# A change to a kernel

A Trainium2 kernel in raw Bass. Each change is traced through the code before it is run; then its result is given, and at the end why.

## The inputs

From the reference program:

~~~python
kernel_name = 'mk_adaln_attn_ffn_d2_seqx_r4_dc7b98'
~~~

The reference program's inputs, by name, type and shape:

~~~text
x: float32 [2, 1024, 256]
condB_tauraws: float32 [2]
cond_256: float32 [2, 64]
condB_bn2: float32 [2]
cond_1024: float32 [2, 256]
itok_B_0_2: int32 [2]
condB_zX: float32 [2]
condB_zY: float32 [2]
condB_zR: float32 [2]
itok_B_0_7: int32 [2]
L0_cond_tau_ctx: float32 []
L0_cond_Wg: float32 [256, 512]
L0_cond_bg: float32 [256]
L0_cond_Wn1: float32 [64, 256]
L0_cond_bn1: float32 [64]
L0_cond_Wsoma: float32 [256, 256]
L0_cond_bsoma: float32 [256]
L0_cond_Wtemp: float32 [256, 256]
L0_cond_btemp: float32 [256]
L0_cond_Wout: float32 [256, 256]
L0_cond_gamma: float32 [256]
L0_cond_beta: float32 [256]
L0_attn_ln1_w: float32 [256]
L0_attn_ln1_b: float32 [256]
L0_attn_in_proj_w: float32 [1160, 256]
L0_attn_conv_w: float32 [640, 4]
L0_attn_conv_b: float32 [640]
L0_attn_dt_bias: float32 [8]
L0_attn_A_log: float32 [8]
L0_attn_D: float32 [8]
L0_attn_norm_w: float32 [512]
L0_attn_out_proj_w: float32 [256, 512]
L0_attn_ln2_w: float32 [256]
L0_attn_ln2_b: float32 [256]
L0_attn_mlp_w1: float32 [1024, 256]
L0_attn_mlp_b1: float32 [1024]
L0_attn_mlp_w2: float32 [256, 1024]
L0_attn_mlp_b2: float32 [256]
L0_cond2_W1: float32 [256, 64]
L0_cond2_b1: float32 [64]
L0_cond2_v: float32 [64]
L0_ffn_keys: float32 [16, 256]
L0_ffn_w1: float32 [16, 1024, 256]
L0_ffn_b1: float32 [16, 1024]
L0_ffn_w2: float32 [16, 256, 1024]
L0_ffn_b2: float32 [16, 256]
L0_ffn_rw: float32 [16, 256]
L0_ffn_rb: float32 [16]
L1_attn_Wq: float32 [256, 256]
L1_attn_Wk: float32 [256, 256]
L1_attn_Wv: float32 [256, 256]
L1_attn_Wo: float32 [256, 256]
L1_attn_lambda_q1: float32 [32]
L1_attn_lambda_k1: float32 [32]
L1_attn_lambda_q2: float32 [32]
L1_attn_lambda_k2: float32 [32]
L1_attn_gamma: float32 [64]
L1_cond2_weight: float32 [8, 256, 256]
L1_cond2_bias: float32 [8, 256]
L1_ffn_wg: float32 [256, 8]
L1_ffn_w1: float32 [8, 256, 1024]
L1_ffn_b1: float32 [8, 1024]
L1_ffn_w2: float32 [8, 1024, 256]
L1_ffn_b2: float32 [8, 256]
~~~

## The kernel

This version passes the check below. Parts that the changes do not touch are left out, as marked.

~~~python
from contextlib import ExitStack
import numpy as np
import concourse.bass as bass
from concourse import mybir
F32 = mybir.dt.float32
I32 = mybir.dt.int32
U32 = mybir.dt.uint32
BF16 = mybir.dt.bfloat16
F32R = mybir.dt.float32r
ALU = mybir.AluOpType
ACT = mybir.ActivationFunctionType
AX = mybir.AxisListType
B, T, E = 2, 1024, 256
N = B * T
P = 128
NT = N // P
TB = T // P
EB = E // P
W = 512
# ... lines 20 to 23 left out
FF = 1024
FB = FF // P
E0, TOPK = 16, 4
# ... lines 27 to 38 left out
def offsets(table):
    at, out = 0, {}
# ... lines 41 to 46 left out
CONST_AT, NCONST = offsets(CONSTS)
def shape_constants():
    c = np.zeros((P, NCONST), np.float32)
    k = np.arange(P)
    def put(name, a):
        at, n = CONST_AT[name]
# ... lines 53 to 76 left out
def cond_phase(nc, k):
    ps, c = k.ps, k.col
    with ExitStack() as ctx:
        def sb(name, shape, dt=F32):
            return ctx.enter_context(nc.sbuf_tensor(name, shape, dt))
# ... lines 82 to 100 left out
        def _(sp):
# ... lines 102 to 112 left out
            sp.dma_start(k.X[:, :, 0:E], k.d["x"].rearrange("(i p) e -> p i e", p=P)).then_inc(k.s_x, 16)
# ... lines 114 to 118 left out
            sp.dma_start(k.b2a[:, :], k.d["b2a"]).then_inc(k.s_wB, 16)
# ... lines 120 to 124 left out
        def _(pe):
# ... lines 126 to 160 left out
            for i in range(NT):
# ... lines 162 to 165 left out
                for j in range(EB):
                    last = nc.tensor.matmul(ps[:, g % 8, h * E:(h + 1) * E], somT[:, j, i * P:(i + 1) * P],
                                            k.wout[:, j, :], start=(h == 0 and j == 0), stop=(j == EB - 1),
                                            skip_group_check=True)
# ... lines 170 to 198 left out
        def _(dve):
            then = chain(k, dve, "dve")
            nc.vector.memset(k.eps[:, :], EPS).then_inc(k.c_init, 1)
            nc.vector.memset(k.X[:, :, E:E + 1], 1.0).then_inc(k.c_init, 1)
# ... lines 203 to 209 left out
            for d in range(2):
                nc.vector.tensor_tensor(bw[:, :, d], bl[:, :, d], tmp[:, 6:8], ALU.subtract).then_inc(k.c_bdiff, 1)
            dve.wait_ge(k.s_wA, 16 * 5)
            for d in range(2):
                nc.vector.tensor_scalar(w2b[:, d, :], k.const("ones")[0:HID], c("wn2", d)[0:HID], None,
                                        ALU.mult).then_inc(k.c_w2b, 1)
# ... lines 216 to 258 left out
            for i in range(NT):
                g, h = OUT + i // 2, i % 2
                nc.vector.tensor_scalar(k.res0[:, i, :], ps[:, g % 8, h * E:(h + 1) * E], mv[:, i, 0:1],
                                        rstd[:, i:i + 1], ALU.subtract, ALU.mult).then_inc(k.c_norm, 1)
# ... lines 263 to 277 left out
            for i in range(NT):
                nc.vector.tensor_scalar(k.hn[:, i, :], k.res0[:, i, :], mv[:, i, 0:1], rstd[:, i:i + 1],
                                        ALU.subtract, ALU.mult).then_inc(k.c_hn, 1)
# ... lines 281 to 291 left out
def chain(k, eng, name):
    sem, count = k.chains[name]
    def then(ins):
        count[0] += 1
        ins.then_inc(sem, 1)
        eng.wait_ge(sem, count[0])
    return then
def transpose_phase(nc, k, src, dst, wname, bname, s, loads=None):
    with nc.Block() as block:
# ... lines 301 to 310 left out
        def evacuate(eng, which):
            for g in range(which, NW * EB, 2):
                w, f = g // EB, g % EB
                eng.wait_ge(s["mm"], g + 1)
# ... lines 315 to 333 left out
def inproj_phase(nc, k):
    ps = k.ps
    with ExitStack() as ctx:
        def sb(name, shape, dt=F32):
            return ctx.enter_context(nc.sbuf_tensor(name, shape, dt))
# ... lines 339 to 344 left out
        def _(pe):
# ... lines 346 to 363 left out
            nc.tensor.matmul(ps[0:DS, DT, P:2 * P], k.const("ones", 0, DS), k.dtA[:, :], start=False, stop=True,
                             skip_group_check=True).then_inc(k.i_cs, 1)
        @block.scalar
        def _(act):
            then = chain(k, act, "act")
            nc.scalar.activation(k.expA[:, :], k.row("alog", 0, NH), ACT.Exp).then_inc(k.i_expA, 1)
            for g in range(CB * NW):
# ... lines 371 to 378 left out
                at = 3 + (w % 2) * W
# ... lines 380 to 431 left out
def ssd_phase(nc, k):
    ps = k.ps
    Z, XT, BC, SEG, YD, YO, S = 0, 1, 2, 3, 5, 6, 7
    with ExitStack() as ctx:
        def sb(name, shape, dt=F32):
            return ctx.enter_context(nc.sbuf_tensor(name, shape, dt))
# ... lines 438 to 461 left out
        def _(pe):
            def prepare(i):
                tok = slice(i * P, (i + 1) * P)
                if i:
                    pe.wait_ge(k.m_xst, i)
                for f in range(4):
                    last = nc.tensor.transpose(ps[:, XT, f * P:(f + 1) * P], k.post[:, f, tok], k.const("ident"))
                last.then_inc(k.m_xt, 1)
                if i:
                    pe.wait_ge(k.m_bcu, 2 * i)
                nc.tensor.transpose(ps[:, BC, 0:DS], k.post[0:DS, 4, tok], k.const("ident", 0, DS)[0:DS, :])
                nc.tensor.matmul(ps[:, BC, P:2 * P], k.post[0:DS, 4, tok], k.CT[:, tok], start=True,
                                 stop=True).then_inc(k.m_bc, 1)
                pe.wait_ge(k.m_G, i + 1)
                if i:
                    pe.wait_ge(k.m_E, i)
                for q in range(NH):
                    last = nc.tensor.matmul(ps[:, SEG + q // 4, (q % 4) * P:(q % 4 + 1) * P], G[:, i % 2, q, :],
                                            k.const("le"), start=(q % 4 == 0), stop=True, skip_group_check=True)
                last.then_inc(k.m_seg, 1)
                if i:
                    pe.wait_ge(k.m_sz, i)
                for j in range(EB):
                    last = nc.tensor.matmul(ps[:, Z, :], k.hT[:, j, tok], k.win[:, j, 0:DI], start=(j == 0),
                                            stop=(j == EB - 1))
                last.then_inc(k.m_z, 1)
            def combine(i):
# ... lines 489 to 493 left out
                for q in range(NH):
                    last = nc.tensor.matmul(ps[:, YD, q * HD:(q + 1) * HD], M[:, i % 2, q, :],
                                            xdt[:, i % 2, q * HD:(q + 1) * HD], start=(q == 0), stop=True,
                                            skip_group_check=True)
# ... lines 498 to 516 left out
        def _(act):
# ... lines 518 to 521 left out
            for i in range(NT):
# ... lines 523 to 526 left out
                nc.scalar.copy(xst[:, i % 2, :], ps[:, XT, :]).then_inc(k.m_xst, 1)
# ... lines 528 to 571 left out
        def _(dve):
            then = chain(k, dve, "dve")
            def prepare(i):
                dve.wait_ge(k.m_bc, i + 1)
                if i >= 2:
                    dve.wait_ge(k.m_S, i - 1 - (i - 1) // TB)
                nc.vector.tensor_copy(Bt[:, i % 2, :], ps[:, BC, 0:DS]).then_inc(k.m_bcu, 1)
                if i:
                    dve.wait_ge(k.m_M, i)
                nc.vector.tensor_tensor(cbm[:, :], ps[:, BC, P:2 * P], k.const("le"), ALU.mult).then_inc(k.m_bcu, 1)
                dve.wait_ge(k.m_bcu, 2 * i + 2)
                dve.wait_ge(k.m_E, i + 1)
                if i >= 2:
                    dve.wait_ge(k.m_yd, i - 1)
                nc.vector.tensor_tensor(M[:, i % 2, :, :], Ex[:, :, :],
                                        cbm[:, :].unsqueeze(1).to_broadcast([P, NH, P]), ALU.mult).then_inc(k.m_M, 1)
                dve.wait_ge(k.m_tz, i + 1)
                nc.vector.scalar_tensor_tensor(sz[:, i % 2, :], sz[:, i % 2, :], 1.0, ps[:, Z, :], ALU.add,
                                               ALU.mult).then_inc(k.m_sz, 1)
# ... lines 591 to 621 left out
def outproj_phase(nc, k):
    ps = k.ps
    with ExitStack() as ctx:
        def sb(name, shape, dt=F32):
            return ctx.enter_context(nc.sbuf_tensor(name, shape, dt))
# ... lines 627 to 630 left out
        TR, OUT = 0, 4
# ... lines 632 to 690 left out
def load_mlp(k):
    def loads(sp):
# ... lines 693 to 695 left out
def mlp_phase(nc, k):
    ps = k.ps
    with ExitStack() as ctx:
        def parts(name, shape):
            return [ctx.enter_context(nc.sbuf_tensor(name + part, shape, F32R)) for part in "hl"]
        w1, w2 = parts("mw1_", [P, EB, FF]), parts("mw2_", [P, FB, E])
        hTp = parts("mhT_", [P, EB, N])
        hidp = parts("mhid_", [P, FB, W])
# ... lines 704 to 733 left out
        def _(act):
            act.wait_ge(k.s_mw, 16)
            nc.scalar.copy(w1[0][:, :, :], k.mw1[:, :, :]).then_inc(k.p_wh, 1)
            act.wait_ge(k.s_mw2, 16)
            nc.scalar.copy(w2[0][:, :, :], k.mw2[:, :, :]).then_inc(k.p_wh, 1)
# ... lines 739 to 745 left out
        def _(pool):
            for n, (parts_, whole) in enumerate(((w1, k.mw1), (w2, k.mw2))):
                pool.wait_ge(k.p_wh, n + 1)
                nc.gpsimd.tensor_tensor(parts_[1][:, :, :], whole[:, :, :], parts_[0][:, :, :],
                                        ALU.subtract).then_inc(k.p_w, 1)
        @block.vector
        def _(dve):
            for w in range(NW):
# ... lines 754 to 757 left out
                nc.vector.tensor_tensor(lo, x, hi, ALU.subtract).then_inc(k.p_in, 1)
            for w in range(NW):
                if w:
                    dve.wait_ge(k.p_down, 4 * w)
                for f in range(FB):
                    g = w * FB + f
                    dve.wait_ge(k.p_act, g + 1)
                    nc.vector.tensor_copy(hidp[0][:, f, :], hid[:, f, :]).then_inc(k.p_hi, 1)
                    dve.wait_ge(k.p_hi, g + 1)
                    nc.vector.tensor_tensor(hidp[1][:, f, :], hid[:, f, :], hidp[0][:, f, :],
                                            ALU.subtract).then_inc(k.p_lo, 1)
# ... lines 769 to 773 left out
def pool_phase(nc, k):
    ps = k.ps
    A, ROW, MISC, UU = 0, 2, 4, 5
    PO = (6, 7, 0, 1)
    with ExitStack() as ctx:
        def sb(name, shape, dt=F32):
            return ctx.enter_context(nc.sbuf_tensor(name, shape, dt))
# ... lines 781 to 789 left out
        it = sb("it", [P, B], I32)
# ... lines 791 to 846 left out
        def _(act):
# ... lines 848 to 852 left out
            for w in range(NW):
                act.wait_ge(k.q_row, w + 1)
                nc.scalar.copy(srow[:, w * W:(w + 1) * W], ps[:, ROW + w % 2, :]).then_inc(k.q_srow, 1)
# ... lines 856 to 864 left out
        def _(dve):
            then = chain(k, dve, "dve")
            nc.vector.tensor_scalar(vb[:, :], k.const("ones")[0:HID], k.col("c2v", 0)[0:HID], None,
                                    ALU.mult).then_inc(k.q_vb, 1)
# ... lines 869 to 884 left out
            for b in range(B):
                dve.wait_ge(k.q_srow, 2 * (b + 1))
                s = srow[:, b * T:(b + 1) * T]
                then(nc.vector.tensor_reduce(mx[:, :], s.rearrange("p (c t) -> p c t", c=TB), AX.X, ALU.max))
                nc.vector.tensor_tensor(ex[:, b, :], scol[:, b * TB:(b + 1) * TB], mx[:, :],
                                        ALU.subtract).then_inc(k.q_ex, 1)
                then(nc.vector.tensor_tensor(mxd[:, :], mx[0:8, :], k.const("ident", 0, 8)[0:8], ALU.mult))
                then(nc.vector.tensor_reduce(mxc[:, b:b + 1], mxd[:, :], AX.X, ALU.add))
                dve.wait_ge(k.q_exp, b + 1)
                nc.vector.tensor_tensor(e8[:, b, :, :], k.const("delta8", 0, 64).rearrange("p (c q) -> p c q", c=8),
# ... lines 895 to 900 left out
                blend(pen[:, :], (k.const("penp"), k.const("pens"), k.const("penc")), b)
                pb = k.const("penb", 0, 24)[0:8].rearrange("p (q c) -> p q c", q=3)
# ... lines 903 to 909 left out
                then(nc.vector.tensor_scalar(srev[:, 0:TB], k.const("cntp", 0, TB), -1.0, T + 1.0, ALU.mult, ALU.add))
                then(nc.vector.tensor_scalar(srev[:, TB:2 * TB], k.const("cntp", 0, TB), 0.0, T - 1.0, ALU.mult,
                                             ALU.add))
                blend(cb, (k.const("cntp", 0, TB), srev[:, 0:TB], srev[:, TB:2 * TB]), b)
# ... lines 914 to 917 left out
                then(nc.vector.tensor_tensor(den[:, i:i + 1], ps[:, PO[i % 4], E:E + 1], cnt[:, i:i + 1], ALU.mult))
                then(nc.vector.reciprocal(den[:, i:i + 1], den[:, i:i + 1]))
                nc.vector.tensor_scalar(pool_rows[:, i, :], ps[:, PO[i % 4], 0:E], den[:, i:i + 1], None,
                                        ALU.mult).then_inc(k.q_out, 1)
JT = dict(sel=0, n=17, base=33, free=49, pairs=66, blk=82)
JOB = 256
# ... lines 924 to 930 stand in the diff
        k2 = sb("k2", [P, EB, E0])
        G = sb("Gr", [P, EB, E0])
        rb = sb("rbk", [P, E0])
        lg = sb("lg", [P, NT, E0])
        v8 = sb("v8", [P, NT, 8])
        i8 = sb("i8", [P, NT, 8], U32)
# ... lines 937 to 941 left out
        a = sb("act", [1, E0, NB])
        rk = sb("rk", [1, E0, NB])
        nj = sb("nj", [1, 6, E0])
        big = sb("big", [1, E0 * NB * NB])
        lst = sb("lst", [1, E0, NB])
        perm = sb("perm", [1, E0, E0])
        jf = sb("jf", [1, JT["blk"] + E0 * NB])
        block = ctx.enter_context(nc.Block())
        @block.tensor
        def _(pe):
            pe.wait_ge(k.r_k2, 1)
            for j in range(EB):
                last = nc.tensor.matmul(ps[:, KK, 0:E0], k.const("ones"), k2[:, j, :], start=(j == 0),
# ... lines 955 to 957 left out
            for i in range(NT):
                for j in range(EB):
                    last = nc.tensor.matmul(ps[:, LG, i * E0:(i + 1) * E0], k.hT[:, j, i * P:(i + 1) * P], G[:, j, :],
                                            start=(i == 0 and j == 0), stop=(j == EB - 1), skip_group_check=True)
            last.then_inc(k.r_lg, 1)
            pe.wait_ge(k.r_wd, 1)
            nc.tensor.matmul(ps[:, CNT, 0:NT * E0], k.const("ones"), k.wE[:, :, :].rearrange("p e i -> p (e i)"),
                             start=True, stop=True).then_inc(k.r_cnt, 1)
            for g in range(NW):
                for t in range(4):
# ... lines 968 to 973 stand in the diff
            nc.scalar.activation(w4[:, :, :], w4[:, :, :], ACT.Exp).then_inc(k.r_exp, 1)
# ... lines 975 to 980 stand in the diff
            load_first_mixture(sp, k, 0, 0)
        @block.gpsimd
        def _(pool):
            for j in range(EB):
                nc.gpsimd.tensor_copy(k.hTh[:, j, :], k.hT[:, j, :]).then_inc(k.r_hi, 1)
            pool.wait_ge(k.r_lg, 1)
            for j in range(EB):
                pool.wait_ge(k.r_hi, j + 1)
                nc.gpsimd.tensor_tensor(k.hTl[:, j, :], k.hT[:, j, :], k.hTh[:, j, :], ALU.subtract)
        @block.vector
        def _(dve):
# ... lines 992 to 996 left out
            then(nc.vector.tensor_tensor(rb[:, :], k.row("rb", 0, E0), ps[:, KK, 0:E0], ALU.subtract))
            dve.wait_ge(k.r_lg, 1)
            then(nc.vector.tensor_tensor(lg[:, :, :], ps[:, LG, 0:NT * E0].rearrange("p (i e) -> p i e", e=E0),
# ... lines 1000 to 1005 left out
            nc.vector.tensor_tensor(w4[:, :, :], v8[:, :, 0:TOPK], v8[:, :, 0:1].to_broadcast([P, NT, TOPK]),
                                    ALU.subtract).then_inc(k.r_v, 1)
# ... lines 1008 to 1010 left out
            then(nc.vector.tensor_reduce(den[:, :], w4[:, :, :], AX.X, ALU.add))
# ... lines 1012 to 1015 left out
            for q in range(TOPK):
                wide = lambda ap: ap.to_broadcast([P, NT, E0])
                then(nc.vector.tensor_tensor(oh[:, :, :], k.const("iota", 0, E0).unsqueeze(1).to_broadcast([P, NT, E0]),
# ... lines 1019 to 1023 left out
            sums = ps[0:1, CNT, 0:NT * E0].rearrange("p (e b t) -> p e b t", e=E0, b=NB)
            then(nc.vector.tensor_reduce(a[:, :, :], sums, AX.X, ALU.add))
            then(nc.vector.tensor_scalar(a[:, :, :], a[:, :, :], 0.0, None, ALU.is_gt))
            then(nc.vector.tensor_reduce(nj[:, 0, :], a[:, :, :], AX.X, ALU.add))
# ... lines 1028 to 1040 left out
            def permute(out, values):
                then(nc.vector.tensor_tensor(pick, pm, values.to_broadcast([1, E0, E0]), ALU.mult))
                then(nc.vector.tensor_reduce(out, pick, AX.X, ALU.add))
            permute(jf[:, JT["sel"]:JT["sel"] + E0], iota.unsqueeze(1))
            then(nc.vector.memset(jf[:, JT["sel"] + E0:JT["n"]], 0.0))
            nc.vector.tensor_copy(k.jobs[:, 0:JT["n"]], jf[:, 0:JT["n"]]).then_inc(k.r_sel, 1)
            permute(jf[:, JT["n"]:JT["n"] + E0], nj[:, 0:1, :])
            then(nc.vector.memset(rk[:, :, 0:1], 0.0))
            for q in range(1, NB):
                then(nc.vector.tensor_tensor(rk[:, :, q:q + 1], rk[:, :, q - 1:q], a[:, :, q - 1:q], ALU.add))
            eq = big[:, 0:E0 * NB * NB].rearrange("p (e r b) -> p e r b", e=E0, r=NB)
            then(nc.vector.tensor_tensor(a[:, :, :], a[:, :, :], iota[:, 0:NB].unsqueeze(1).to_broadcast([1, E0, NB]),
                                         ALU.mult))
            for e in range(E0):
                then(nc.vector.tensor_tensor(eq[:, e], rk[:, e:e + 1, :].to_broadcast([1, NB, NB]),
                                             iota[:, 0:NB].unsqueeze(2).to_broadcast([1, NB, NB]), ALU.is_equal))
                then(nc.vector.tensor_tensor(eq[:, e], eq[:, e], a[:, e:e + 1, :].to_broadcast([1, NB, NB]), ALU.mult))
            then(nc.vector.tensor_reduce(lst[:, :, :], eq, AX.X, ALU.add))
            for q in range(NB):
                permute(jf[:, JT["blk"] + q:JT["blk"] + E0 * NB:NB], lst[:, :, q].unsqueeze(1))
# ... lines 1061 to 1063 left out
            then(nc.vector.tensor_reduce(jf[:, JT["pairs"]:JT["pairs"] + 1], nj[:, 3, 0:E0 // 2], AX.X, ALU.add))
# ... lines 1065 to 1068 left out
            then(nc.vector.tensor_tensor(jb, jb, jn, ALU.subtract))
            then(nc.vector.memset(jf[:, JT["free"]:JT["free"] + 2], 0.0))
            then(nc.vector.tensor_copy(jf[:, JT["free"] + 2:JT["free"] + E0 + 1], jf[:, JT["base"] + 1:JT["base"] + E0]))
            nc.vector.tensor_copy(k.jobs[:, JT["n"]:], jf[:, JT["n"]:])
def product3(nc, out, lhs, rhs, start, stop, **kw):
    for n, (a, b) in enumerate(((0, 0), (0, 1), (1, 0))):
        last = nc.tensor.matmul(out, lhs[a], rhs[b], start=(start and n == 0), stop=(stop and n == 2), **kw)
    return last
def job_entry(eng, k, name, at, limit):
    return eng.value_load(k.jobs[0:1, bass.ds(at + JT[name], 1)], min_val=0, max_val=limit)
def load_first_mixture(sp, k, s, q):
    e = job_entry(sp, k, "sel", s, E0 - 1)
    sp.dma_start(k.w1s[q][:, :, :], k.d["ew1"][bass.ds(e, 1)].squeeze(0)).then_inc(k.s_e[q], 16)
    sp.dma_start(k.w2s[q][:, :, :], k.d["ew2"][bass.ds(e, 1)].squeeze(0)).then_inc(k.s_e[q], 16)
    sp.dma_start(k.b1s[q][:, :], k.d["eb1"][bass.ds(e, 1)].squeeze(0)).then_inc(k.s_e[q], 16)
def experts_phase(nc, k):
    ps = k.ps
# ... lines 1086 to 1118 stand in the diff
        @block.sync
        def _(sp):
            pairs = entry(sp, "pairs", 0, E0 // 2)
# ... lines 1122 to 1151 stand in the diff
                    for j in range(EB):
                        last = product3(nc, ps[:, f // 2, (f % 2) * JOB:(f % 2 + 1) * JOB],
                                        [w[:, j, f * P:(f + 1) * P] for w in w1[q]],
                                        [k.hTh[:, j, tok], k.hTl[:, j, tok]], f % 2 == 0 and j == 0, j == EB - 1,
# ... lines 1156 to 1192 stand in the diff
            dve.sem_inc(k.e_lo, PAIRS)
# ... lines 1194 to 1204 stand in the diff
                    f = slice(2 * g, 2 * g + 2)
                    dve.wait_ge(k.e_act, n * FB + (FB + 2 * g + 2))
                    nc.vector.tensor_copy(hi[:, f, :], hid[:, f, :]).then_inc(k.e_dhi, 1)
                    dve.wait_ge(k.e_dhi, n * PAIRS + (g + 1))
                    nc.vector.tensor_tensor(lo[:, f, :], hid[:, f, :], hi[:, f, :], ALU.subtract).then_inc(k.e_lo, 1)
                for t in range(TILES):
                    dve.wait_ge(k.e_down, n * TILES + (TILES + t + 1))
                    dve.wait_ge(k.e_y, n * TILES + (TILES + t))
# ... lines 1213 to 1225 stand in the diff
        def sb(name, shape, dt=F32):
            return ctx.enter_context(nc.sbuf_tensor(name, shape, dt))
        nb = sb("nb", [P, EB, N])
        du = k.att[:, :, :].rearrange("p i e -> p (i e)").rearrange("p (f n) -> p f n", f=EB)
        z = sb("zc", [P, 2, B])
        block = ctx.enter_context(nc.Block())
        LAP, Q, K, V = 0, 8, 16, 24
# ... lines 1233 to 1237 left out
        def _(pe):
            for w in range(NW):
                for f in range(EB):
                    for j in range(EB):
                        last = nc.tensor.matmul(ps[:, EB * w + f, :],
                                                k.const("lap", j * E + f * P, P), k.hT[:, j, w * W:(w + 1) * W],
# ... lines 1244 to 1267 left out
        def _(act):
            for w in range(NW):
# ... lines 1270 to 1278 left out
                for f in range(EB):
                    act.wait_ge(k.l_qk, 4 * w + EB + f + 1)
                    nc.scalar.copy(k.kT[:, f, w * W:(w + 1) * W], ps[:, (K + EB * w + f) % 8, :]).then_inc(k.l_k, 1)
# ... lines 1282 to 1314 left out
def attention_phase(nc, k):
    ps = k.ps
    TR, PV = 4, 6
    with ExitStack() as ctx:
        def sb(name, shape, dt=F32):
            return ctx.enter_context(nc.sbuf_tensor(name, shape, dt))
# ... lines 1321 to 1337 left out
        at, first = 0, []
# ... lines 1339 to 1347 left out
        def _(pe):
# ... lines 1349 to 1363 left out
            def turn(n):
                pe.wait_ge(k.a_d, n + 1)
                for g, blks in enumerate(groups(n)):
                    if first[n] + g >= 2:
                        pe.wait_ge(k.a_ev, first[n] + g - 1)
# ... lines 1369 to 1372 left out
            def product(n):
# ... lines 1374 to 1376 left out
                for g, blks in enumerate(groups(n)):
                    pe.wait_ge(k.a_ev, first[n] + g + 1)
# ... lines 1379 to 1393 left out
        def _(act):
            act.wait_ge(k.a_lam, 1)
            nc.scalar.activation(lam[:, 64:66], lam[:, 64:66], ACT.Exp).then_inc(k.a_lexp, 1)
            def turn(n):
                for g, blks in enumerate(groups(n)):
                    act.wait_ge(k.a_tr, first[n] + g + 1)
# ... lines 1400 to 1404 left out
            def exponentials(n, u):
                wide = (unit(n)[1] + 1) * P
                act.wait_ge(k.a_max, 2 * n + u + 1)
                if n >= 3 and u == 0:
                    act.wait_ge(k.a_tr, first[n - 2])
# ... lines 1410 to 1418 left out
        def _(dve):
            then = chain(k, dve, "dve")
            nc.vector.tensor_copy(identb[:, :], k.const("ident")).then_inc(k.a_mask, 1)
            nc.vector.tensor_copy(maskb[:, :], k.const("causal")).then_inc(k.a_mask, 1)
# ... lines 1423 to 1509 left out
def subject_phase(nc, k):
    ps = k.ps
    with ExitStack() as ctx:
        def sb(name, shape, dt=F32):
            return ctx.enter_context(nc.sbuf_tensor(name, shape, dt))
        it = sb("it1", [1, B], I32)
# ... lines 1516 to 1530 left out
        LG, CUM = 0, 1
# ... lines 1532 to 1546 left out
        def _(pe):
# ... lines 1548 to 1557 left out
            for i in range(NT):
                for j in range(EB):
                    last = nc.tensor.matmul(ps[:, LG, i * E1:(i + 1) * E1], cT[:, j, i * P:(i + 1) * P],
                                            wgt[:, j, :], start=(i == 0 and j == 0), stop=(j == EB - 1),
                                            skip_group_check=True)
# ... lines 1563 to 1574 left out
            nc.tensor.matmul(ps[:, CUM, P:2 * P], k.const("ones"), o, start=True, stop=True).then_inc(k.u_cum, 1)
# ... lines 1576 to 1589 left out
        def _(dve):
# ... lines 1591 to 1601 left out
            nc.vector.tensor_tensor(lg[:, :, :], lg[:, :, :], v8[:, :, 0:1].to_broadcast(wide),
                                    ALU.subtract).then_inc(k.u_sub, 1)
# ... lines 1604 to 1626 left out
def dispatch_phase(nc, k):
    ps = k.ps
    with ExitStack() as ctx:
# ... lines 1630 to 1662 left out
        def _(act):
            act.wait_ge(k.s_f[0], 32)
            nc.scalar.copy(k.fp1[0][:, :, :], k.fw1[0][:, :, :]).then_inc(k.f_h1, 1)
            for g in range(ST // 2):
                act.wait_ge(k.v_tr, g + 1)
                nc.scalar.copy(k.xsT[0][:, :, g * 2 * P:(g + 1) * 2 * P], bank(g)).then_inc(k.v_hi, 1)
        @block.vector
        def _(dve):
# ... lines 1671 to 1673 left out
            nc.vector.tensor_tensor(k.fp1[1][:, :, :], k.fw1[0][:, :, :], k.fp1[0][:, :, :],
                                    ALU.subtract).then_inc(k.f_split, 1)
            dve.wait_ge(k.f_h2, 1)
            nc.vector.tensor_tensor(k.fp2[1][:, :, :], k.fw2[0][:, :, :], k.fp2[0][:, :, :],
                                    ALU.subtract).then_inc(k.f_split, 1)
            for g in range(ST // 2):
                at = slice(g * 2 * P, (g + 1) * 2 * P)
                dve.wait_ge(k.v_hi, g + 1)
                nc.vector.tensor_tensor(k.xsT[1][:, :, at], bank(g), k.xsT[0][:, :, at],
                                        ALU.subtract).then_inc(k.v_lo, 1)
# ... lines 1684 to 1686 left out
def capacity_phase(nc, k):
    ps = k.ps
    chunks = [(0, P), (P, P), (2 * P, CAP - 2 * P)]
    NC = len(chunks)
    with ExitStack() as ctx:
        def sb(name, shape, dt=F32):
            return ctx.enter_context(nc.sbuf_tensor(name, shape, dt))
        w1 = [k.fp1, [sb(f"fw1_{part}", [P, EB, FF], F32R) for part in "hl"]]
        w2 = [k.fp2, [sb(f"fw2_{part}", [P, FB, E], F32R) for part in "hl"]]
        RING = 4
        hid = sb("fhid", [P, RING, CAP])
        hidp = [sb(f"fhid{part}", [P, FB, CAP], F32R) for part in "hl"]
        yr = sb("yr", [P, 2, NC, E])
        block = ctx.enter_context(nc.Block())
        DOWN = 4
# ... lines 1702 to 1714 left out
        def _(pool):
            for e in range(1, E1):
                q = e % 2
                pool.wait_ge(k.f_h1, e + 1)
                nc.gpsimd.tensor_tensor(w1[q][1][:, :, :], k.fw1[q][:, :, :], w1[q][0][:, :, :],
                                        ALU.subtract).then_inc(k.f_split, 1)
                pool.wait_ge(k.f_h2, e + 1)
                nc.gpsimd.tensor_tensor(w2[q][1][:, :, :], k.fw2[q][:, :, :], w2[q][0][:, :, :],
                                        ALU.subtract).then_inc(k.f_split, 1)
# ... lines 1724 to 1747 left out
        def high_part(eng, copy, e, dst, src, done):
            if e >= 2:
                eng.wait_ge(k.f_down, NC * (e - 1))
            eng.wait_ge(k.s_f[e % 2], 32 * (e // 2 + 1))
            copy(dst[e % 2][0][:, :, :], src[e % 2][:, :, :]).then_inc(done, 1)
# ... lines 1753 to 1765 left out
        def _(dve):
            for e in range(E1):
# ... lines 1768 to 1771 left out
                for f in range(FB):
                    g = e * FB + f
                    dve.wait_ge(k.f_act, g + 1)
                    nc.vector.tensor_copy(hidp[0][:, f, :], hid[:, g % RING, :]).then_inc(k.f_dhi, 1)
                    dve.wait_ge(k.f_dhi, g + 1)
                    nc.vector.tensor_tensor(hidp[1][:, f, :], hid[:, g % RING, :], hidp[0][:, f, :],
                                            ALU.subtract).then_inc(k.f_lo, 1)
# ... lines 1779 to 1807 left out
def taken(nc):
    def take(names):
        handles = [nc.alloc_semaphore(name) for name in names.split()]
# ... lines 1811 to 1814 left out
def network(nc, d):
# ... lines 1816 to 1819 left out
    with ExitStack() as ctx:
        def sb(name, shape, dt=F32):
            return ctx.enter_context(nc.sbuf_tensor(name, shape, dt))
# ... lines 1823 to 1826 left out
        k.X = sb("X", [P, NT, E + 1])
        k.ps = ctx.enter_context(nc.psum_tensor("ps", [P, 8, W], F32))
        def piece(tensor, table, name, at, n):
            return tensor[:, table[name][0] + at:table[name][0] + at + n]
        k.col = lambda name, at, n=1: piece(k.cols, COL_AT, name, at, n)
        k.row = lambda name, at, n=1: piece(k.rows, ROW_AT, name, at, n)
        k.const = lambda name, at=0, n=P: piece(k.consts, CONST_AT, name, at, n)
        k.s_out, k.s_it1, k.s_wC = taken(nc)("s_out s_it1 s_wC")
        k.chains = {n: (ctx.enter_context(nc.semaphore(f"own_{n}")), [0]) for n in ("dve", "act", "pool")}
        first = taken(nc)
        k.s_small, k.s_rows, k.s_wA, k.s_wB, k.s_x, k.s_xT_0, k.s_xT_1 = first("s_small s_rows s_wA s_wB s_x s_xT_0 s_xT_1")
        k.s_xT_2, k.s_xT_3, k.c_mm, k.c_evac, k.c_ctx, k.c_w2b, k.c_blend = first("s_xT_2 s_xT_3 c_mm c_evac c_ctx c_w2b c_blend")
        k.c_sg, k.c_out, k.c_tau, k.c_bdiff, k.c_bexp, k.c_var, k.c_sd = first("c_sg c_out c_tau c_bdiff c_bexp c_var c_sd")
        k.c_dve, k.c_init, k.c_norm, k.c_aff, k.c_hn = first("c_dve c_init c_norm c_aff c_hn")
        k.i_dt, k.i_evac, k.i_mm, k.i_dtA, k.i_sp, k.i_cs, k.i_expA = first("i_dt i_evac i_mm i_dtA i_sp i_cs i_expA")
        k.i_abs, k.i_ln, k.i_conv, k.i_pad, k.i_silu, k.s_ct, k.s_mw = first("i_abs i_ln i_conv i_pad i_silu s_ct s_mw")
        k.m_xst, k.m_xt, k.m_bcu, k.m_bc, k.m_G, k.m_E, k.m_seg = first("m_xst m_xt m_bcu m_bc m_G m_E m_seg")
        k.m_sz, k.m_z, k.m_M, k.m_xdt, k.m_y2, k.m_yd, k.m_h = first("m_sz m_z m_M m_xdt m_y2 m_yd m_h")
        k.m_y1, k.m_yo, k.m_xdd, k.m_S, k.m_yg, k.m_ss, k.m_xD = first("m_y1 m_yo m_xdd m_S m_yg m_ss m_xD")
        k.o_evac, k.o_tr, k.o_x, k.o_mm, k.o_var, k.o_sd, k.o_add = first("o_evac o_tr o_x o_mm o_var o_sd o_add")
        k.p_act, k.p_up, k.p_x, k.p_down = first("p_act p_up p_x p_down")
# ... lines 1848 to 1854 stand in the diff
        k.q_dex, k.m_tz, k.s_mw2, k.p_w, k.p_wh = first("q_dex m_tz s_mw2 p_w p_wh")
        k.p_in, k.p_inh, k.p_hi, k.p_lo = first("p_in p_inh p_hi p_lo")
        k.s_xT = [k.s_xT_0, k.s_xT_1, k.s_xT_2, k.s_xT_3]
        k.s_e = [k.s_e_0, k.s_e_1]
        with ExitStack() as layer0:
            def arena(name, shape, dt=F32):
                return layer0.enter_context(nc.sbuf_tensor(name, shape, dt))
            k.win = arena("win", [P, EB, 1160])
            k.wop = arena("wop", [P, 4, E])
            k.c2w = arena("c2w", [P, EB, HID])
            k.keysT, k.rwT = (arena(n, [P, EB, E0]) for n in ("keysT", "rwT"))
            k.b2a = arena("b2a", [E0, E])
            k.hT = arena("hT", [P, EB, N])
# ... lines 1868 to 1886 left out
            with ExitStack() as mlp:
                k.mw1 = mlp.enter_context(nc.sbuf_tensor("mw1", [P, EB, FF], F32))
# ... lines 1889 to 1891 left out
            transpose_phase(nc, k, k.X, k.hT, None, None, {"mm": k.t_3})
            stream.close()
            k.hTh, k.hTl = (arena(n, [P, EB, N], F32R) for n in ("hTh", "hTl"))
            pooled = layer0.enter_context(ExitStack())
            k.pooled = pooled.enter_context(nc.sbuf_tensor("pooled", [P, NT, E], F32))
            pool_phase(nc, k)
            transpose_phase(nc, k, k.pooled, k.hT, None, None, {"mm": k.t_4})
            pooled.close()
            k.wE = arena("wE", [P, E0, NT])
            k.wT = k.win[:, :, :].rearrange("p j n -> p (j n)")[0:E0, 0:N]
            k.w1s = [arena(f"ew1s_{q}", [P, EB, FF]) for q in range(2)]
# ... lines 1903 to 1908 stand in the diff
        nc.all_engine_barrier()
        second = taken(nc)
        k.t_5, k.t_6, k.t_7, k.l_mm, k.l_qk, k.l_vm, k.l_du = second("t_5 t_6 t_7 l_mm l_qk l_vm l_du")
        k.l_q, k.l_k, k.l_v, k.l_nb, k.l_zero = second("l_q l_k l_v l_nb l_zero")
        k.a_exp, k.a_qk, k.a_d, k.a_ev, k.a_tr, k.a_att, k.a_pv = second("a_exp a_qk a_d a_ev a_tr a_att a_pv")
        k.a_mask, k.a_lam, k.a_lexp, k.a_max, k.n_sd, k.n_1, k.n_mm = second("a_mask a_lam a_lexp a_max n_sd n_1 n_mm")
# ... lines 1915 to 1922 left out
        with ExitStack() as layer1:
            def arena(name, shape, dt=F32):
                return layer1.enter_context(nc.sbuf_tensor(name, shape, dt))
            with ExitStack() as attn:
# ... lines 1927 to 1933 left out
                transpose_phase(nc, k, k.X, k.hT, None, None, {"mm": k.t_5})
# ... lines 1935 to 1941 left out
            k.put, k.take = arena("put", [P, NT], U32), arena("take", [P, NT], U32)
            k.gate = arena("gate", [P, NT])
            k.fw1 = [arena(f"fw1s_{q}", [P, EB, FF]) for q in range(2)]
            k.fw2 = [arena(f"fw2s_{q}", [P, FB, E]) for q in range(2)]
            k.fp1 = [arena(f"fp1_{part}", [P, EB, FF], F32R) for part in "hl"]
            k.fp2 = [arena(f"fp2_{part}", [P, FB, E], F32R) for part in "hl"]
            k.b2b = arena("b2b", [P, E1, E])
            k.xsT = [arena(f"xsT{part}", [P, EB, SLOTS], F32R) for part in "hl"]
            with nc.sbuf_tensor("rows2", [P, NT, E], F32) as k.rows2, nc.sbuf_tensor("hT2", [P, EB, N], F32) as k.hT:
                transpose_phase(nc, k, k.X, k.hT, None, None, {"mm": k.t_7})
# ... lines 1952 to 2019 left out
~~~

## The check

Each version is built for the chip and then run in the instruction-level simulator with its race detector on. The run must end, and the outputs must be finite and agree with the reference within bounds. A version can fail by a data race, a semaphore race, a deadlock, NaN or inf, wrong values, a read of memory that it has not written, or a refusal by the build. The simulator fills memory that was never written with NaN and refuses most reads of bytes that still belong to an earlier tile. The race detector takes semaphore waits and drains, with what follows from them, as order. Queue order serves between TensorE's matmuls and transposes, except in the row-tile case below; on another engine it does not order a compute instruction's write after an earlier compute instruction's read, whatever the distance. It also counts as data races, when nothing orders them, two engines on one PSUM bank and 32-partition quadrant, reads included; two matmuls from different row tiles of one tiling mode into one bank and quadrant; and two Pool instructions in which different Q7 cores both read or both write the same 16 partitions, the cores being counted from each operand's start partition. A wait on an engine's compute instruction covers its earlier compute instructions. Most reads of SBUF or PSUM bytes last written under another tensor's name are refused, padding included.

## Change 1, to the kernel above

~~~diff
--- before.py
+++ after.py
@@ -924,7 +924,8 @@
 NB = N // JOB
 def route_phase(nc, k):
     ps = k.ps
-    KK, LG, TR, CNT, BO = 0, 1, 2, 6, 7
+    KK, LG, TR, CNT = 0, 1, 2, 6
+    BO = (7, 0, 1)
     with ExitStack() as ctx:
         def sb(name, shape, dt=F32):
             return ctx.enter_context(nc.sbuf_tensor(name, shape, dt))
@@ -968,6 +969,17 @@
                     last = nc.tensor.transpose(ps[0:E0, TR + g, t * P:(t + 1) * P], wd[:, 4 * g + t, :],
                                                k.const("ident"))
                 last.then_inc(k.r_tr, 1)
+            for g in range(NT // 2):
+                if g >= 3:
+                    pe.wait_ge(k.r_b2, g - 2)
+                nc.tensor.matmul(ps[:, BO[g % 3], :].rearrange("p (t e) -> p t e", t=2), k.const("ident"),
+                                 k.X[:, 2 * g:2 * g + 2, 0:E], start=True, stop=True)
+                pe.wait_ge(k.r_wT, g // 2 + 1)
+                for t in range(2):
+                    last = nc.tensor.matmul(ps[:, BO[g % 3], t * E:(t + 1) * E],
+                                            k.wT[:, (2 * g + t) * P:(2 * g + t + 1) * P], k.b2a[:, :], start=False,
+                                            stop=True, skip_group_check=True)
+                last.then_inc(k.r_bo, 1)
         @block.scalar
         def _(act):
             act.wait_ge(k.r_v, 1)
@@ -975,6 +987,14 @@
             for g in range(NW):
                 act.wait_ge(k.r_tr, g + 1)
                 nc.scalar.copy(k.wT[:, g * W:(g + 1) * W], ps[0:E0, TR + g, :]).then_inc(k.r_wT, 1)
+            for g in range(NT // 2):
+                act.wait_ge(k.r_bo, g + 1)
+                nc.scalar.copy(k.X[:, 2 * g:2 * g + 2, 0:E],
+                               ps[:, BO[g % 3], :].rearrange("p (t e) -> p t e", t=2)).then_inc(k.r_b2, 1)
+            act.wait_ge(k.s_e[0], 48)
+            nc.scalar.copy(k.w1p[0][0][:, :, :], k.w1s[0][:, :, :]).then_inc(k.e_h1, 1)
+            nc.scalar.copy(k.b1p[0][:, :], k.b1s[0][:, :]).then_inc(k.e_h1, 1)
+            nc.scalar.copy(k.w2p[0][0][:, :, :], k.w2s[0][:, :, :]).then_inc(k.e_h1, 1)
         @block.sync
         def _(sp):
             sp.wait_ge(k.r_sel, 1)
@@ -1086,33 +1106,24 @@
     with ExitStack() as ctx:
         def sb(name, shape, dt=F32):
             return ctx.enter_context(nc.sbuf_tensor(name, shape, dt))
-        w1s, w2s, b1s = k.w1s, k.w2s, k.b1s
-        w1 = [[sb(f"ew1_{q}{part}", [P, EB, FF], F32R) for part in "hl"] for q in range(2)]
-        w2 = [[sb(f"ew2_{q}{part}", [P, FB, E], F32R) for part in "hl"] for q in range(2)]
-        b1 = [sb(f"eb1_{q}", [P, FB]) for q in range(2)]
+        w1s, w2s, b1s, w1, w2, b1 = k.w1s, k.w2s, k.b1s, k.w1p, k.w2p, k.b1p
         assert FB * JOB == N
         hid = k.hT[:, 0, :].rearrange("p (f t) -> p f t", f=FB)
         hidp = [sb(f"ehid{part}", [P, FB, JOB], F32R) for part in "hl"]
-        DOWN, BO, TILES = 4, 6, JOB // P
+        DOWN, TILES = 4, JOB // P
         PAIRS = FB // 2
         block = ctx.enter_context(nc.Block())
         def entry(eng, name, at, limit):
             return job_entry(eng, k, name, at, limit)
         def following(p, q):
             return (p * 2 + 1, 1, p + 1) if q == 0 else (p * 2 + 2, 0, p + 2)
-        def jobs(eng, each, prepare, begin=None):
+        def jobs(eng, each):
             pairs = entry(eng, "pairs", 0, E0 // 2)
-            if prepare:
-                prepare(0, 0, 1)
-            if begin:
-                begin()
             with eng.Fori(0, pairs) as p:
                 for q in range(2):
                     n = entry(eng, "n", p * 2 + q, NB)
                     base = entry(eng, "base", p * 2 + q, E0 * NB)
                     sel = entry(eng, "sel", p * 2 + q, E0 - 1)
-                    if prepare:
-                        prepare(*following(p, q))
                     with eng.Fori(0, n) as j:
                         blk = entry(eng, "blk", p * (2 * NB) + q * NB + j, NB - 1)
                         each(base + j, q, blk, p, sel)
@@ -1122,30 +1133,46 @@
             with sp.Fori(0, pairs) as p:
                 for q in range(2):
                     s, parity, loads = following(p, q)
-                    sp.wait_ge(k.e_split, s * 3 + 3)
+                    sp.wait_ge(k.e_s2, s + 1)
                     load_first_mixture(sp, k, s, parity)
         @block.gpsimd
         def _(pool):
-            pool.sem_inc(k.e_split, 6)
-            def low_parts(s, q, loads):
-                pool.wait_ge(k.e_h1, s + 1)
-                nc.gpsimd.tensor_tensor(w1[q][1][:, :, :], w1s[q][:, :, :], w1[q][0][:, :, :],
-                                        ALU.subtract).then_inc(k.e_split, 1)
-                pool.wait_ge(k.e_h2, s + 1)
-                nc.gpsimd.tensor_tensor(w2[q][1][:, :, :], w2s[q][:, :, :], w2[q][0][:, :, :],
-                                        ALU.subtract).then_inc(k.e_split, 1)
-                nc.gpsimd.tensor_copy(b1[q][:, :], b1s[q][:, :]).then_inc(k.e_split, 1)
+            pool.sem_inc(k.e_s2, 2)
+            def split(s, q, loads):
+                free = entry(pool, "free", s, E0 * NB)
+                pool.wait_ge(k.s_e[q], loads * 48)
+                pool.wait_ge(k.e_down, free * TILES + TILES)
+                for j in range(EB):
+                    for c in range(FF // W):
+                        at = slice(c * W, (c + 1) * W)
+                        last = nc.gpsimd.tensor_copy(w1[q][0][:, j, at], w1s[q][:, j, at])
+                last.then_inc(k.e_cast, 1)
+                nc.gpsimd.tensor_copy(b1[q][:, :], b1s[q][:, :])
+                pool.wait_ge(k.e_cast, s * 2 - 1)
+                for j in range(EB):
+                    for c in range(FF // W):
+                        at = slice(c * W, (c + 1) * W)
+                        last = nc.gpsimd.tensor_tensor(w1[q][1][:, j, at], w1s[q][:, j, at], w1[q][0][:, j, at],
+                                                       ALU.subtract)
+                last.then_inc(k.e_s1, 1)
+                for f in range(0, FB, 2):
+                    last = nc.gpsimd.tensor_copy(w2[q][0][:, f:f + 2, :], w2s[q][:, f:f + 2, :])
+                last.then_inc(k.e_cast, 1)
+                pool.wait_ge(k.e_cast, s * 2)
+                for f in range(0, FB, 2):
+                    last = nc.gpsimd.tensor_tensor(w2[q][1][:, f:f + 2, :], w2s[q][:, f:f + 2, :],
+                                                   w2[q][0][:, f:f + 2, :], ALU.subtract)
+                last.then_inc(k.e_s2, 1)
             pairs = entry(pool, "pairs", 0, E0 // 2)
-            low_parts(0, 0, 1)
             with pool.Fori(0, pairs) as p:
                 for q in range(2):
-                    low_parts(*following(p, q))
+                    split(*following(p, q))
         @block.tensor
         def _(pe):
             pe.sem_inc(k.e_down, TILES)
             def job(n, q, blk, p, sel):
-                pe.wait_ge(k.e_split, p * 6 + (3 * q + 9))
                 tok = bass.ds(blk * JOB, JOB)
+                pe.wait_ge(k.e_s1, p * 2 + (q + 1))
                 for f in range(FB):
                     if f % 2 == 0:
                         pe.wait_ge(k.e_act, n * FB + (f + 2))
@@ -1156,37 +1183,28 @@
                                         skip_group_check=True)
                     if f % 2:
                         last.then_inc(k.e_up, 1)
-                for t in range(TILES):
-                    pe.wait_ge(k.e_y, n * TILES + (t + 1))
-                    for f in range(FB):
-                        if t == 0 and f % 2 == 0:
-                            pe.wait_ge(k.e_lo, n * PAIRS + (PAIRS + f // 2 + 1))
-                        last = product3(nc, ps[:, DOWN + t, 0:E], [h[:, f, t * P:(t + 1) * P] for h in hidp],
-                                        [w[:, f, :] for w in w2[q]], f == 0, f == FB - 1)
-                    last.then_inc(k.e_down, 1)
-            for i in range(NT):
-                if i >= 2:
-                    pe.wait_ge(k.r_b2, i - 1)
-                nc.tensor.matmul(ps[:, BO + i % 2, 0:E], k.wT[:, i * P:(i + 1) * P], k.b2a[:, :], start=True,
-                                 stop=True).then_inc(k.r_bo, 1)
-            jobs(pe, job, None)
+                pe.wait_ge(k.e_s2, p * 2 + (q + 3))
+                pe.wait_ge(k.e_y, n * TILES + TILES)
+                for g in range(PAIRS):
+                    pe.wait_ge(k.e_lo, n * PAIRS + (PAIRS + g + 1))
+                    for t in range(TILES):
+                        for f in (2 * g, 2 * g + 1):
+                            last = product3(nc, ps[:, DOWN + t, 0:E], [h[:, f, t * P:(t + 1) * P] for h in hidp],
+                                            [w[:, f, :] for w in w2[q]], f == 0, f == FB - 1)
+                        if g == PAIRS - 1:
+                            last.then_inc(k.e_down, 1)
+            jobs(pe, job)
         @block.scalar
         def _(act):
             act.sem_inc(k.e_act, FB)
-            def high_parts(s, q, loads):
-                free = entry(act, "free", s, E0 * NB)
-                act.wait_ge(k.e_y, free * TILES + TILES)
-                act.wait_ge(k.s_e[q], loads * 48)
-                nc.scalar.copy(w1[q][0][:, :, :], w1s[q][:, :, :]).then_inc(k.e_h1, 1)
             def job(n, q, blk, p, sel):
-                act.wait_ge(k.e_split, p * 6 + (3 * q + 9))
                 for f in range(FB):
                     if f % 2 == 0:
                         act.wait_ge(k.e_up, n * PAIRS + (f // 2 + 1))
                         act.wait_ge(k.e_lo, n * PAIRS + (f // 2 + 1))
                     nc.scalar.activation(hid[:, f, :], ps[:, f // 2, (f % 2) * JOB:(f % 2 + 1) * JOB], ACT.Gelu,
                                          bias=b1[q][:, f:f + 1]).then_inc(k.e_act, 1)
-            jobs(act, job, high_parts)
+            jobs(act, job)
         @block.vector
         def _(dve):
             dve.sem_inc(k.e_y, TILES)
@@ -1194,11 +1212,6 @@
             X2 = k.X[:, :, :].rearrange("p i e -> p (i e)")
             wE2 = k.wE[:, :, :].rearrange("p e i -> p (e i)")
             hi, lo = hidp
-            def high_parts(s, q, loads):
-                free = entry(dve, "free", s, E0 * NB)
-                dve.wait_ge(k.e_y, free * TILES + TILES)
-                dve.wait_ge(k.s_e[q], loads * 48)
-                nc.vector.tensor_copy(w2[q][0][:, :, :], w2s[q][:, :, :]).then_inc(k.e_h2, 1)
             def job(n, q, blk, p, e):
                 dve.wait_ge(k.e_down, n * TILES + TILES)
                 for g in range(PAIRS):
@@ -1213,13 +1226,11 @@
                     x = X2[:, bass.ds(blk * (TILES * (E + 1)) + t * (E + 1), E)]
                     nc.vector.scalar_tensor_tensor(x, ps[:, DOWN + t, 0:E], wE2[:, bass.ds(e * NT + blk * TILES + t, 1)],
                                                    x, ALU.mult, ALU.add).then_inc(k.e_y, 1)
-            def second_biases():
-                for i in range(NT):
-                    dve.wait_ge(k.r_bo, i + 1)
-                    nc.vector.tensor_tensor(k.X[:, i, 0:E], k.X[:, i, 0:E], ps[:, BO + i % 2, 0:E],
-                                            ALU.add).then_inc(k.r_b2, 1)
-                dve.wait_ge(k.r_b2, NT)
-            jobs(dve, job, high_parts, second_biases)
+            nc.vector.tensor_tensor(w1[0][1][:, :, :], w1s[0][:, :, :], w1[0][0][:, :, :],
+                                    ALU.subtract).then_inc(k.e_s1, 1)
+            nc.vector.tensor_tensor(w2[0][1][:, :, :], w2s[0][:, :, :], w2[0][0][:, :, :],
+                                    ALU.subtract).then_inc(k.e_s2, 1)
+            jobs(dve, job)
 def laplace_phase(nc, k):
     ps = k.ps
     with ExitStack() as ctx:
@@ -1848,7 +1859,7 @@
         k.r_k2, k.r_kk, k.r_G, k.r_lg, k.r_wd, k.r_cnt, k.r_tr = first("r_k2 r_kk r_G r_lg r_wd r_cnt r_tr")
         k.r_wT, k.r_b2, k.r_bo, k.r_v, k.r_exp, k.r_sel, k.e_y = first("r_wT r_b2 r_bo r_v r_exp r_sel e_y")
         k.e_act, k.e_up, k.e_down, k.s_e_0, k.s_e_1, k.r_hi = first("e_act e_up e_down s_e_0 s_e_1 r_hi")
-        k.e_split, k.e_h1, k.e_h2, k.e_lo, k.e_dhi = first("e_split e_h1 e_h2 e_lo e_dhi")
+        k.e_s1, k.e_s2, k.e_cast, k.e_h1, k.e_lo, k.e_dhi = first("e_s1 e_s2 e_cast e_h1 e_lo e_dhi")
         k.t_1, k.t_2, k.t_3, k.t_4, k.s_it = first("t_1 t_2 t_3 t_4 s_it")
         k.q_tanh, k.q_a, k.q_vb, k.q_srow, k.q_row, k.q_col, k.q_e8 = first("q_tanh q_a q_vb q_srow q_row q_col q_e8")
         k.q_U, k.q_sum, k.q_D, k.q_out, k.q_pool, k.q_ex, k.q_exp = first("q_U q_sum q_D q_out q_pool q_ex q_exp")
@@ -1903,6 +1914,9 @@
             k.w2s = [arena(f"ew2s_{q}", [P, FB, E]) for q in range(2)]
             k.b1s = [arena(f"eb1s_{q}", [P, FB]) for q in range(2)]
             k.jobs = arena("jobs", [1, JT["blk"] + E0 * NB], I32)
+            k.w1p = [[arena(f"ew1_{q}{part}", [P, EB, FF], F32R) for part in "hl"] for q in range(2)]
+            k.w2p = [[arena(f"ew2_{q}{part}", [P, FB, E], F32R) for part in "hl"] for q in range(2)]
+            k.b1p = [arena(f"eb1_{q}", [P, FB]) for q in range(2)]
             route_phase(nc, k)
             experts_phase(nc, k)
         nc.clear_and_free_semaphores(first.handles)
~~~

### Trace

1. Hunks in order.
- `route_phase` banks: `KK, LG, TR, CNT = 0, 1, 2, 6`, `BO = (7, 0, 1)`.
- Route PE: eight groups of identity×X plus wT×b2a into banks 7, 0, 1; semaphores `r_b2`, `r_wT`, `r_bo`.
- Route ACT: copies PSUM back to X, then casts mixture 0 into `w1p[0][0]`, `b1p[0]`, `w2p[0][0]` (`e_h1`).
- `experts_phase`: split buffers become `k.w1p/w2p/b1p`; `prepare` and `begin` go.
- SP waits on `e_s2`; Pool does the whole split (`e_cast`, `e_s1`, `e_s2`).
- PE waits on `e_s1`, `e_s2`; the down loop is reordered over g, t.
- ACT and DVE lose `high_parts`; DVE gains two subtractions with `e_s1` and `e_s2`.
- `network`: new semaphore names, and arenas for the split buffers.

2. Do banks 0 and 1 still have readers when route PE reuses them? DVE reads KK for `rb` and LG for `lg`. PE passes `pe.wait_ge(k.r_wd, 1)` before CNT and the transposes. The increment of `r_wd` is not printed, but `wE` depends on the top-k made from `lg`, so it follows both reads. Bank 6, which DVE still reads, is not in `BO`. No conflict is visible.

3. Bank reuse by hand.
- g=0 writes bank 7, g=1 bank 0, g=2 bank 1.
- g=3 waits `r_b2` ≥ 1, which is ACT's read of bank 7. g=7 uses bank 0 and waits 5, the read of g=4, also bank 0.
- The `r_wT` waits are g//2+1 = 1,1,2,2,3,3,4,4, matching ACT's four copies of 512 tokens.
- ACT needs `r_tr` only, which PE finishes first, so no cycle forms.

4. Accumulation in one bank: the identity product, start=True, writes all 512 columns, and the K=16 products with start=False add to set bits. The Trainium skill's PSUM page states that a matmul without `first_mm` adds where the bit is set. Both start at row 0, and TensorE queue order serves. ACT's write of X tiles 2g, 2g+1 waits `r_bo` ≥ g+1, after PE's read of those tiles. Column E of X is untouched. Values hold.

5. ACT's cast of mixture 0: `act.wait_ge(k.s_e[0], 48)` equals three DMAs of 16 from `load_first_mixture(sp, k, 0, 0)`. Nothing later waits on `e_h1`; is the reader in `experts_phase` ordered? `k.jobs[:, JT["n"]:]` is written last by DVE with no increment and read by every engine's `value_load` in the next block, so the passing version shows that the block end orders phases. The DVE subtractions therefore see finished casts.

6. Removed waits.
- The old PE and ACT waits on `e_split` covered w1, w2 and b1 of the current mixture. Now PE waits `e_s1` before the up products and `e_s2` before the down products; ACT gets b1 through `e_up`.
- The old free waits on `e_y` become Pool's `e_down` ≥ free*2+2. For s=2, `free` is base[1], the number of jobs of mixture 0, so buffer 0 is no longer read by PE. ACT's use of `b1[0]` precedes those down products through `e_act` and `e_lo`.
- `free` index 16 at p=7 lies in 49..65, inside the table.

7. Pool split by hand.
- s=1: `e_cast` 1 after w1, wait 1; 2 after w2, wait 2.
- s=2: waits 3, then 4. Each low part reads high parts after the wait. The uncounted b1 copy precedes the `e_s1` increment on the same engine, whose wait covers it.
- All operands are SBUF on 128 partitions, legal for Pool.

8. The semaphores `e_s1` and `e_s2` now have two incrementing engines in this block: DVE for mixture 0 (`.then_inc(k.e_s1, 1)`, `.then_inc(k.e_s2, 1)`) and Pool for mixtures 1 and up. Is Pool's first increment ordered after DVE's?
- Pool starts with `pool.sem_inc(k.e_s2, 2)`.
- SP at p=0, q=0 has s=1 and waits `e_s2` ≥ 2. Pool's 2 meets it alone. The loads go into stage 1.
- Pool's `split(1, 1, 1)` waits `s_e[1]` ≥ 48 and `e_down` ≥ 0*2+2 = 2. PE's `pe.sem_inc(k.e_down, TILES)` meets the latter before any job.
- Pool then casts and does `last.then_inc(k.e_s1, 1)`. None of these waits touches DVE.
So no line orders Pool's increment after DVE's.

9. The waits that this affects.
- PE's first job, p=0, q=0, waits `e_s1` ≥ 1. The value 1 can come from DVE (w1[0] low written) or Pool (w1[1] low written). Only the first makes `w1[0][1]` readable.
- PE then waits `e_s2` ≥ 3: 2 from `sem_inc` plus 1, either DVE's for w2[0] or Pool's for w2[1].
- SP at p=0, q=1 has s=2 and waits `e_s2` ≥ 3. If Pool's increment supplies it, SP overwrites `w1s[0]`, `w2s[0]` while DVE may still read them.
In the version before, `e_split` was incremented by Pool alone, so this ambiguity is new.

10. Does timing hide it? DVE needs two 2048-element fp32 subtractions, about 2.3 µs each. Pool must first receive two 1 MiB loads and then cast. DVE probably arrives first, so the wrong data need not appear, and an actual-order view may show no data race. The waits can nevertheless be met by different unordered increments, which is the semaphore fault independent of arrival times.

11. Remaining places. Down order: g then t, with banks 4 and 5 accumulating separately; start only at f=0, stop at f=7; `e_down` rises once per t at g=3, total 2 per job. The `e_y` wait n*2+2 covers the previous job's reads of both banks. `e_lo` waits n*4+4+g+1 match PAIRS=4 and the initial 4. SBUF: the split buffers move from the experts block to the arena, and route now holds them with its small tiles; the unprinted sizes prevent a total.

12. Weighing: route arithmetic and bank order close. The two-engine increments of `e_s1` and `e_s2` stay unordered on every schedule, and PE's first wait is the earliest to be ambiguous. The data race on `w1[0][1]` or the staging buffers is only a possible consequence. The forecast is a semaphore race.

Verdict before the run: it fails with a semaphore race (chance of passing: 8 in 100).

### Result

The version failed with a semaphore race.

~~~text
SemaphoreRace: Pool (I-4811) increments semaphore 198:e_s1 from 1 to 2 and is not ordered after PE (I-11863)'s wait for it >= 1, which can be met by DVE (I-5565) (incremented it to 1) and also by this update: on hardware the wait may pass after either.
~~~

## Trying a fix

Step 8 found this fault: Pool (I-4811) raises `e_s1` from 1 to 2, unordered after DVE (I-5565), which PE (I-11863) counts. Pool must await both DVE splits. DVE also gets the initial 2 of `e_s2`: its own increment is unordered against SP's wait for 2.

~~~diff
--- before.py
+++ after.py
@@ -1138,5 +1138,6 @@
         @block.gpsimd
         def _(pool):
-            pool.sem_inc(k.e_s2, 2)
+            pool.wait_ge(k.e_s1, 1)
+            pool.wait_ge(k.e_s2, 3)
             def split(s, q, loads):
                 free = entry(pool, "free", s, E0 * NB)
@@ -1227,4 +1228,5 @@
                     nc.vector.scalar_tensor_tensor(x, ps[:, DOWN + t, 0:E], wE2[:, bass.ds(e * NT + blk * TILES + t, 1)],
                                                    x, ALU.mult, ALU.add).then_inc(k.e_y, 1)
+            dve.sem_inc(k.e_s2, 2)
             nc.vector.tensor_tensor(w1[0][1][:, :, :], w1s[0][:, :, :], w1[0][0][:, :, :],
                                     ALU.subtract).then_inc(k.e_s1, 1)
~~~

Every Pool increment of `e_s1` and `e_s2` now follows the DVE increments that PE and SP count. DVE supplies 2 and then 1 in its own order, so SP's wait for 2 also closes. Totals stay unchanged, and DVE needs nothing from Pool before its subtractions, so no cycle appears. The remaining risk is a second fault in the reworked split or down loops; their printed counts close. Chance of passing: 85 in 100.

The patched version passed the check.

The run confirms that the patch cures the `e_s1` race and that no second fault shows in the simulator; it was not run on a chip. Moving the initial 2 to DVE is a precaution: with `pool.sem_inc(k.e_s2, 2)` left in Pool, DVE's increment would be ordered neither after SP's wait for 2 nor after the 2 which that wait counts, though alone, at 1, it could not meet that wait. The message names only `e_s1`, and no run tested the move alone. Pool's first cast can no longer overlap DVE's subtractions; both waits could stand nearer the first increments.

## Why change 1 failed

The deciding rule agrees with the message: an increment that a wait did not count is safe when it is ordered after the wait, or after the increments that the wait counted. The patch supplies the second order. Before the change Pool alone incremented `e_split`, so its own order protected these waits.

By the code, if Pool came first on a chip, PE could read an unfinished `w1[0][1]`. Step 10 expects DVE first, so actual harm is unclear.

The trace in hindsight. Steps 8 and 9 decided it and hold. Step 2 rested on an unprinted increment of `r_wd`, step 5 inferred the order at the block end from `k.jobs`, and step 10's order of arrival is a guess, though the message's count agrees with DVE first in that run. Step 11 formed no space total; the failing version was built and ran, so space is settled. The patched version keeps the route and down-product changes of steps 2 to 5 and 11, so those doubts close in the simulator. The `e_s2` ambiguity of step 9 is removed there too, by `pool.wait_ge(k.e_s2, 3)`.

To carry over. When a change moves the first iteration's work to another engine but keeps one counting semaphore, check each low-count wait that the increments of either engine can meet: the second engine's increments must be ordered after that wait, or after the first engine's increments that it counts. With neither order, such a wait may pass on the wrong increment.
